# Expert outputs accumulated straight into the output tensor, with spare rows computed for padding slots

A Trainium2 kernel in raw Bass, reviewed for correctness before it was run.

## The reference

~~~python
import numpy as np
import jax
import jax.numpy as jnp
def _softmax(x, axis=-1):
    return jax.nn.softmax(x, axis=axis)
def _gelu(x):
    return jax.nn.gelu(x, approximate=True)
def _silu(x):
    return jax.nn.silu(x)
def _sigmoid(x):
    return jax.nn.sigmoid(x)
def _layernorm(x, axis=-1, eps=1e-05):
    m = jnp.mean(x, axis=axis, keepdims=True)
    v = jnp.var(x, axis=axis, keepdims=True)
    return (x - m) / jnp.sqrt(v + eps)
def _scatter_add(tgt, idx, src, axis=0):
    return tgt.at[idx].add(src)
def _segment_sum(src, seg, n):
    return jax.ops.segment_sum(src, seg, n)
kernel_name = 'mk_gps_d1_gnn_r8_33d41a'
def setup_inputs(seed: int=0):
    np.random.seed(seed)
    _w = jnp.asarray
    def _rec_inputs():
        import jax
        import jax.numpy as jnp
        _gk = jax.random.key(seed)
        x = -0.0003713 + 1 * jax.random.normal(jax.random.fold_in(_gk, 1), (6250, 256), jnp.float32)
        src = jax.random.randint(jax.random.fold_in(_gk, 2), (100000,), 0, 6250, jnp.int32)
        dst = jax.random.randint(jax.random.fold_in(_gk, 3), (100000,), 0, 6250, jnp.int32)
        _o = jnp.argsort(dst, stable=True)
        src = src[_o]
        dst = dst[_o]
        return (x, src, dst)
    x, src, dst = _rec_inputs()
    def _L0_gnn_setup():
        import jax, jax.numpy as jnp
        import numpy as np
        N = 6250
        E = 100000
        DIN = 256
        DOUT = 256
        key = jax.random.key(seed)
        k1, k2, k3, k4 = jax.random.split(key, 4)
        x = jax.random.normal(k1, (N, DIN), dtype=jnp.float32)
        src = jax.random.randint(k2, (E,), 0, N, dtype=jnp.int32)
        dst = jax.random.randint(k3, (E,), 0, N, dtype=jnp.int32)
        edge_index = jnp.stack([src, dst])
        gain = 1.414
        limit = gain * np.sqrt(6.0 / (DIN + DOUT))
        W = jax.random.uniform(k4, (DIN, DOUT), dtype=jnp.float32, minval=-limit, maxval=limit)
        return {'x': x, 'W': W, 'edge_index': edge_index}
    _L0_gnn_all = _L0_gnn_setup()
    _L0_gnn_in = {k: v for k, v in _L0_gnn_all.items() if k in ('W',)}
    del _L0_gnn_all
    def _L0_mix_setup():
        import jax, jax.numpy as jnp
        import numpy as np
        D_MODEL = 256
        NUM_HEADS = 8
        DEPTH = D_MODEL // NUM_HEADS
        B, L = (32, 512)
        def _feature_map(x):
            return jax.nn.elu(x) + 1.0
        key = jax.random.key(seed)
        ks = jax.random.split(key, 9)
        sc = 1.0 / np.sqrt(D_MODEL)
        return {'x': jax.random.normal(ks[0], (B, L, D_MODEL), dtype=jnp.float32), 'wq': jax.random.normal(ks[1], (D_MODEL, D_MODEL), dtype=jnp.float32) * sc, 'bq': jnp.zeros((D_MODEL,), dtype=jnp.float32), 'wk': jax.random.normal(ks[2], (D_MODEL, D_MODEL), dtype=jnp.float32) * sc, 'bk': jnp.zeros((D_MODEL,), dtype=jnp.float32), 'wv': jax.random.normal(ks[3], (D_MODEL, D_MODEL), dtype=jnp.float32) * sc, 'bv': jnp.zeros((D_MODEL,), dtype=jnp.float32), 'wo': jax.random.normal(ks[4], (D_MODEL, D_MODEL), dtype=jnp.float32) * sc, 'bo': jnp.zeros((D_MODEL,), dtype=jnp.float32)}
    _L0_mix_all = _L0_mix_setup()
    _L0_mix_in = {k: v for k, v in _L0_mix_all.items() if k in ('wq', 'bq', 'wk', 'bk', 'wv', 'bv', 'wo', 'bo')}
    del _L0_mix_all
    def _L0_ffn_setup():
        import jax, jax.numpy as jnp
        import numpy as np
        TOP_K = 2
        LN_EPS = 1e-05
        key = jax.random.key(seed)
        ks = jax.random.split(key, 8)
        B, S, D, E, H = (16, 1024, 256, 8, 1024)
        x = jax.random.normal(ks[0], (B, S, D), dtype=jnp.float32)
        Wr = jax.random.normal(ks[1], (D, E), dtype=jnp.float32) * 0.1
        br = jnp.zeros((E,), dtype=jnp.float32)
        ln_g = jnp.ones((E, D), dtype=jnp.float32)
        ln_b = jnp.zeros((E, D), dtype=jnp.float32)
        W1 = jax.random.normal(ks[2], (E, D, H), dtype=jnp.float32) * (1.0 / np.sqrt(D))
        b1 = jnp.zeros((E, H), dtype=jnp.float32)
        W2 = jax.random.normal(ks[3], (E, H, D), dtype=jnp.float32) * (1.0 / np.sqrt(H))
        b2 = jnp.zeros((E, D), dtype=jnp.float32)
        return {'x': x, 'Wr': Wr, 'br': br, 'ln_g': ln_g, 'ln_b': ln_b, 'W1': W1, 'b1': b1, 'W2': W2, 'b2': b2}
    _L0_ffn_all = _L0_ffn_setup()
    _L0_ffn_in = {k: v for k, v in _L0_ffn_all.items() if k in ('Wr', 'br', 'ln_g', 'ln_b', 'W1', 'b1', 'W2', 'b2')}
    del _L0_ffn_all
    return {'x': x, 'src': src, 'dst': dst, 'L0_gnn_W': _L0_gnn_in['W'], 'L0_mix_wq': _L0_mix_in['wq'], 'L0_mix_bq': _L0_mix_in['bq'], 'L0_mix_wk': _L0_mix_in['wk'], 'L0_mix_bk': _L0_mix_in['bk'], 'L0_mix_wv': _L0_mix_in['wv'], 'L0_mix_bv': _L0_mix_in['bv'], 'L0_mix_wo': _L0_mix_in['wo'], 'L0_mix_bo': _L0_mix_in['bo'], 'L0_ffn_Wr': _L0_ffn_in['Wr'], 'L0_ffn_br': _L0_ffn_in['br'], 'L0_ffn_ln_g': _L0_ffn_in['ln_g'], 'L0_ffn_ln_b': _L0_ffn_in['ln_b'], 'L0_ffn_W1': _L0_ffn_in['W1'], 'L0_ffn_b1': _L0_ffn_in['b1'], 'L0_ffn_W2': _L0_ffn_in['W2'], 'L0_ffn_b2': _L0_ffn_in['b2']}
def reference(x, src, dst, L0_gnn_W, L0_mix_wq, L0_mix_bq, L0_mix_wk, L0_mix_bk, L0_mix_wv, L0_mix_bv, L0_mix_wo, L0_mix_bo, L0_ffn_Wr, L0_ffn_br, L0_ffn_ln_g, L0_ffn_ln_b, L0_ffn_W1, L0_ffn_b1, L0_ffn_W2, L0_ffn_b2):
    import jax
    import jax.numpy as jnp
    def _L0_gnn_ref(x, W, edge_index):
        import jax, jax.numpy as jnp
        import numpy as np
        N = 6250
        E = 100000
        DIN = 256
        DOUT = 256
        h = x @ W
        n = h.shape[0]
        src, dst = (edge_index[0], edge_index[1])
        mask = (src != dst).astype(h.dtype)
        loops = jnp.arange(n, dtype=src.dtype)
        fsrc = jnp.concatenate([src, loops])
        fdst = jnp.concatenate([dst, loops])
        w_cnt = jnp.concatenate([mask, jnp.ones(n, h.dtype)])
        deg = jax.ops.segment_sum(w_cnt, fdst, num_segments=n)
        dinv = jnp.where(deg > 0, jax.lax.rsqrt(deg), 0.0)
        edge_weight = dinv[fsrc] * dinv[fdst] * w_cnt
        out = jax.ops.segment_sum(edge_weight[:, None] * h[fdst], fsrc, num_segments=n)
        return out
    def _L0_mix_ref(x, wq, bq, wk, bk, wv, bv, wo, bo):
        import jax, jax.numpy as jnp
        import numpy as np
        D_MODEL = 256
        NUM_HEADS = 8
        DEPTH = D_MODEL // NUM_HEADS
        B, L = (32, 512)
        def _feature_map(x):
            return jax.nn.elu(x) + 1.0
        b, l, _ = x.shape
        q = (x @ wq + bq).reshape(b, l, NUM_HEADS, DEPTH)
        k = (x @ wk + bk).reshape(b, l, NUM_HEADS, DEPTH)
        v = (x @ wv + bv).reshape(b, l, NUM_HEADS, DEPTH)
        q = _feature_map(q)
        k = _feature_map(k)
        kv = jnp.einsum('blhd,blhe->bhde', k, v)
        k_sum = jnp.sum(k, axis=1)
        qkv = jnp.einsum('blhd,bhde->blhe', q, kv)
        normalizer = jnp.einsum('blhd,bhd->blh', q, k_sum) + 1e-06
        out = qkv / normalizer[..., None]
        out = out.reshape(b, l, D_MODEL)
        return out @ wo + bo
    def _L0_ffn_ref(x, Wr, br, ln_g, ln_b, W1, b1, W2, b2):
        import jax, jax.numpy as jnp
        import numpy as np
        TOP_K = 2
        LN_EPS = 1e-05
        B, S, D = x.shape
        N = B * S
        xt = x.reshape(N, D)
        logits = xt @ Wr + br
        probs = jax.nn.softmax(logits, axis=-1)
        top_p, top_idx = jax.lax.top_k(probs, TOP_K)
        weights = top_p / top_p.sum(axis=-1, keepdims=True)
        mu = xt.mean(axis=-1, keepdims=True)
        var = ((xt - mu) ** 2).mean(axis=-1, keepdims=True)
        xn = (xt - mu) * jax.lax.rsqrt(var + LN_EPS)
        xe = xn[None, :, :] * ln_g[:, None, :] + ln_b[:, None, :]
        h = jax.nn.gelu(jnp.einsum('end,edh->enh', xe, W1) + b1[:, None, :], approximate=False)
        y = jnp.einsum('enh,ehd->end', h, W2) + b2[:, None, :]
        y_tok = jnp.transpose(y, (1, 0, 2))
        sel = jnp.take_along_axis(y_tok, top_idx[:, :, None], axis=1)
        out = (weights[:, :, None] * sel).sum(axis=1)
        return out.reshape(B, S, D)
    edge_index = jnp.stack([src, dst])
    xn = _layernorm(x, axis=-1)
    x = x + _L0_gnn_ref(xn, L0_gnn_W, edge_index) + _L0_mix_ref(xn[None], L0_mix_wq, L0_mix_bq, L0_mix_wk, L0_mix_bk, L0_mix_wv, L0_mix_bv, L0_mix_wo, L0_mix_bo)[0]
    x = x + _L0_ffn_ref(_layernorm(x, axis=-1)[None], L0_ffn_Wr, L0_ffn_br, L0_ffn_ln_g, L0_ffn_ln_b, L0_ffn_W1, L0_ffn_b1, L0_ffn_W2, L0_ffn_b2)[0]
    return x
_drawn_inputs = setup_inputs
def setup_inputs(seed=0):
    import zlib
    import numpy as np
    out = dict(_drawn_inputs(seed))
    spreads = {'L0_mix_bq': (0.0, 0.8),
     'L0_mix_bk': (0.0, 0.8),
     'L0_mix_bv': (0.0, 0.1),
     'L0_mix_bo': (0.0, 0.1),
     'L0_ffn_br': (0.0, 0.1),
     'L0_ffn_ln_g': (1.0, 0.2),
     'L0_ffn_ln_b': (0.0, 0.1),
     'L0_ffn_b1': (0.0, 0.1),
     'L0_ffn_b2': (0.0, 0.1)}
    factors = {'L0_mix_wq': 3.548}
    for name, (base, spread) in spreads.items():
        noise = np.random.default_rng([zlib.crc32(name.encode()), seed]).standard_normal(out[name].shape)
        drawn = base * np.exp(spread * noise) if base else spread * noise
        out[name] = jnp.asarray(drawn.astype(out[name].dtype))
    for name, factor in factors.items():
        out[name] = (out[name] * factor).astype(out[name].dtype)
    return out
~~~

## The kernel before

This version passed the check below.

Parts that the change does not touch are left out, as marked.

~~~python
import concourse.bass as bass
from concourse import mybir
from contextlib import ExitStack
F32, BF16, I32, I16 = mybir.dt.float32, mybir.dt.bfloat16, mybir.dt.int32, mybir.dt.int16
ALU = mybir.AluOpType
ACT = mybir.ActivationFunctionType
AX = mybir.AxisListType
P = 128
N_NODES = 6250
D = 256
KD = D // P
NT = -(-N_NODES // P)
LAST = N_NODES - (NT - 1) * P
N_EDGES = 100000
DEPTH = 32
LN_EPS = 1e-5
EC = 784
FULL = N_EDGES // P
REST = N_EDGES - FULL * P
TPARTS, TPART = 7, NT // 7
HB = EC // NT
GT = 2
GN = GT * P
NGR = -(-NT // GT)
NBK = NGR + 1
ROW = 4
SORTN = 864
GSTEPS = 9
NG = SORTN // (8 * GSTEPS)
GV = 8 * GSTEPS
GR = GV // ROW
RPC = P // ROW
CODE = 13
MASK = (1 << 2 * CODE) - 1
FLAG = 0x40000000
PAD = NGR * GN
UNROLL = 4
BATCHES = 4
NROWS = SORTN // ROW
ROWS_MAX = (N_EDGES + (ROW - 1) * NGR * P) // ROW
CHUNKS_MAX = (ROWS_MAX + (RPC - 1) * NGR) // RPC
STEPS = -(-CHUNKS_MAX // (BATCHES * UNROLL))
CHUNKS = STEPS * BATCHES * UNROLL
CG = 8
CPAD = CG * P
E = 8
TOPK = 2
H = 1024
KH = H // P
ST = (N_NODES * TOPK - E) // P + E
SLOTS = ST * P
LGROUPS = [range(a, b) for a, b in zip((0, 6, 16, 32), (6, 16, 32, NT))]
NPAIR = (NT + 1) // 2
PICKS = TOPK * NT
PC = 14
assert EC % NT == 0 and SORTN % (8 * GSTEPS) == 0 and NT % 4 == 1 and ST % 2 == 1
CT_DVE = 14
HG = 4
# ... lines 59 to 64 left out
class Chain:
    def __init__(self, eng, sem):
        self.eng, self.sem, self.count = eng, sem, 0
    def add(self, ins):
        self.count += 1
        return ins.then_inc(self.sem, 1)
    def sync(self):
        self.eng.wait_ge(self.sem, self.count)
    def link(self, ins):
        self.add(ins)
        self.sync()
def when(eng, tick, sem, value):
    if not isinstance(value, int):
# ... lines 78 to 88 left out
        body(t, t % slots)
def gps_layer(nc, x, src, dst, src_rest, dst_rest, gnn_w, wq, bq, wkv, bkv, wo, bo,
              wr, br, ln_gT, ln_bT, w1, b1, w2, b2, out):
    ctx = ExitStack()
    with ctx:
        def sb(name, words, dt=F32):
            return ctx.enter_context(nc.sbuf_tensor(name, [P, words], dt))
        def sem(name):
            return ctx.enter_context(nc.semaphore(name))
        def dram(name, shape, dt):
            return nc.dram_tensor(name, shape, dt, kind="Internal").ap()
        table = dram("table", [(NT + 2) * P, D], F32)
        edge_rows = dram("edge_rows", [CPAD * RPC, ROW], I32)
        chunk_groups = dram("chunk_groups", [CPAD // UNROLL], I32)
        token_x = dram("token_x", [NT * P, D], F32)
        sums = dram("sums", [(NT + 1) * P, D], F32)
        gates = dram("gates", [(PICKS + 1) * P, 1], F32)
        slot_experts = dram("slot_experts", [P], I32)
        W1A = sb("W1A", E * KD * H)
        W2A = sb("W2A", E * KH * D)
        ACC = sb("ACC", (NT + 1) * D)
        CONST = sb("CONST", 4 * P)
        SMALL = sb("SMALL", 27 * 50)
        BIG = sb("BIG", 5650)
        S1, S2 = KD * NT * P, NT * D
        def piece(area, at, n, dt=F32):
            words = n if dt in (F32, I32) else (n + 1) // 2
            ap = area[:, at:at + words]
            return ap if dt == F32 else ap.bitcast(dt)
        def grid(area, at, a, b, dt=F32):
            return piece(area, at, a * b, dt).rearrange("p (a b) -> p a b", b=b)
        ident, iota, tri, ones = (CONST[:, k * P:(k + 1) * P] for k in range(4))
        acc = grid(ACC, 0, NT + 1, D)
        def small(k, n=NT, dt=F32):
            return piece(SMALL, 50 * k, n, dt)
        rstd, nmr, mask, dinv, junk = (small(k) for k in range(5))
        gate0, gate1 = small(5), small(6)
        bqc, pcol = small(9, KD), piece(SMALL, 452, 1)
        g_s, b_s = grid(SMALL, 454, KD, E), grid(SMALL, 470, KD, E)
        col = [small(k, 50) for k in range(10, 24)]
# ... lines 129 to 162 left out
        NF = SORTN - EC
# ... lines 164 to 168 left out
        NH = P // DEPTH
# ... lines 170 to 177 left out
        G = [grid(BIG, UNROLL * D * s, UNROLL, D) for s in range(BATCHES)]
        dst_T, lo_neg = piece(W2A, S2, CHUNKS, I32), piece(W2A, S2 + CHUNKS, CHUNKS)
        OH = [grid(area, at, UNROLL, GN) for area, at in ((BIG, 4098), (W2A, S2 + 2 * CHUNKS))]
        group_row = W2A[0:1, S2 + 2976:S2 + 2976 + CPAD // UNROLL].bitcast(I32)
        iota2 = piece(W2A, S2 + 3232, GN)
        NE = NT * E
        R0 = KD * H * 4 + E * D
        logits, pick0, pick1, both, tmp, rank, totals, runs = (grid(W1A, R0 + NE * k, NT, E) for k in range(8))
        xs2 = [grid(BIG, 512 * s, 2, D) for s in range(4)]
        x2T = [grid(BIG, 2048 + 512 * s, 2 * KD, P) for s in range(4)]
        wr_s, br_s = grid(BIG, 5448, KD, E), piece(BIG, 5464, E)
        stats2 = grid(BIG, 5150, NT, 6)
        expert_m8 = grid(BIG, 4192, NT, E)
        exp_tot, exp_tiles, exp_base, slot_e, exp_i = (piece(BIG, 4592 + 16 * k, E) for k in range(5))
        expI = piece(BIG, 4680, E, I32)
        pc_digits = grid(BIG, 0, P, PC, BF16)
        pc_at = [grid(BIG, 896 * (1 + s), P, PC, BF16) for s in range(2)]
        pc_tile = [grid(BIG, 2688 + 736 * s, ST, PC, BF16) for s in range(2)]
        pc_tokens = [grid(W1A, R0 + 8 * NE + 1472 * s, 2 * ST, PC, BF16) for s in range(2)]
        slotI, digitI = piece(BIG, 4900, PICKS, I32), piece(BIG, 5000, PICKS, I32)
        slot_at, slot_tile, pick_col = (piece(BIG, 5100 + 50 * k, PICKS, BF16) for k in range(3))
        row_1, dump_row, dump_pick = piece(BIG, 5250, 1), piece(BIG, 5251, 1), piece(BIG, 5252, 1)
        zero_row = BIG[0:1, 5260:5260 + ST].bitcast(BF16)
        row_f, tok_f, unused, unused_at, pick_f = (piece(BIG, 1600 + 110 * k, ST) for k in range(5))
        gates_T = BIG[0:NT, 5376:5376 + TOPK * P]
        slot_token, slot_row, slot_pick = piece(SMALL, 700, ST, I32), piece(SMALL, 0, ST, I32), piece(SMALL, 490, ST, I32)
        slot_eI = piece(BIG, 4690, 1, I32)
        b1_s = piece(SMALL, 600, E * KH)
        w1_buf = [grid(W1A, KD * H * s, KD, H) for s in range(4)]
        b2_all = piece(W1A, KD * H * 4, E * D)
        x_in = [piece(area, at + 256 * s, D) for area, at in ((BIG, 0), (SMALL, 820)) for s in range(2)]
        x_inT = [grid(BIG, 512 + 256 * s, KD, P) for s in range(2)]
        hidT = [grid(BIG, 3072 + H * s, KH, P) for s in range(2)]
        y_out = [piece(BIG, 5120, D), piece(BIG, 5376, D)]
        y_plain, slot_gate = piece(BIG, 1024, D), piece(BIG, 1280, ST)
        expert_row = tri[0:1, 0:P].bitcast(I32)
        B = [ctx.enter_context(nc.psum_tensor(f"B{k}", [P, 512], F32)) for k in range(8)]
        tk_v, tk_a, tk_t, tk_g, tk_s = (sem(n) for n in ("tk_v", "tk_a", "tk_t", "tk_g", "tk_s"))
        dve_steps, act_steps, pool_steps = sem("dve_steps"), sem("act_steps"), sem("pool_steps")
        consts_ready = sem("consts_ready")
        pads_set = sem("pads_set")
# ... lines 219 to 241 left out
            [[sem(f"gath{s}_{k}") for k in range(UNROLL // 2)] for s in range(BATCHES)], sem("onehot_ready"), sem("seg"), sem("added"))
        w1_in, w2_in, lnb_in, b2_in = [sem(f"w1_in{s}") for s in range(4)], sem("w2_in"), sem("lnb_in"), sem("b2_in")
        router_in, norm2_ready = sem("router_in"), sem("norm2_ready")
        x2T_ps, x2T_ready, logit_ps = sem("x2T_ps"), sem("x2T_ready"), sem("logit_ps")
        res_ready, pc_rows = sem("res_ready"), sem("pc_rows")
        pick_ready, gap_ready, gap_exp, ranks_ps, places_ready = (
            sem("pick_ready"), sem("gap_ready"), sem("gap_exp"), sem("ranks_ps"), sem("places_ready"))
        slot_e_ready, slot_e_out, slot_e_in = sem("slot_e_ready"), sem("slot_e_out"), sem("slot_e_in")
        xs_ready, xs_out = sem("xs_ready"), [sem(f"xs_out{s}") for s in range(4)]
        pc_ready, pc_used, tokens_ps, slots_ready, zero_ready = sem("pc_ready"), sem("pc_used"), sem("tokens_ps"), sem("slots_ready"), sem("zero_ready")
        gates_ready, gates_T_ps, gates_T_ready, gates_out = sem("gates_ready"), sem("gates_T_ps"), sem("gates_T_ready"), sem("gates_out")
        rows_known, gate_in, sums_set = sem("rows_known"), [sem(f"gate_in{s}") for s in range(4)], sem("sums_set")
        xs_in, xsT_ps, xsT_ready = [sem(f"xs_in{s}") for s in range(4)], sem("xsT_ps"), sem("xsT_ready")
        hid_ps, hid_ready = sem("hid_ps"), sem("hid_ready")
        y_ps, y_free, y_ready, y_sent = sem("y_ps"), sem("y_free"), sem("y_ready"), [sem("y_sent0"), sem("y_sent1")]
        o_sent = sem("o_sent")
        block = ctx.enter_context(nc.Block())
        @block.sync
        def _(sp):
            sp.dma_start(srcI[:, 0:FULL], src).then_inc(edges_in, 16)
            sp.dma_start(dstI[:, 0:FULL], dst).then_inc(edges_in, 16)
            sp.wait_ge(pads_set, 1)
            with nc.allow_non_contiguous_dma(reason="one edge per partition"):
                sp.dma_start(srcI[0:REST, FULL:FULL + 1], src_rest).then_inc(edges_in, 16)
                sp.dma_start(dstI[0:REST, FULL:FULL + 1], dst_rest).then_inc(edges_in, 16)
            sp.dma_start(bias_in3[:, 0:2 * D], bkv.to_broadcast([3, 2 * D])).then_inc(bias3_in, 16)
            sp.dma_start(bias_in3[:, 2 * D:3 * D], bo.to_broadcast([3, D])).then_inc(bias3_in, 16)
            sp.dma_start(xr[:, 0:NT - 1, :], x[0:(NT - 1) * P, :].rearrange("(t p) d -> p t d", p=P)).then_inc(x_in_s, 16)
            sp.dma_start(xr[0:LAST, NT - 1, :], x[(NT - 1) * P:N_NODES, :]).then_inc(x_in_s, 16)
            sp.dma_start(wkv_s, wkv.rearrange("(k p) n -> p k n", p=P)).then_inc(weights_in, 16)
            sp.dma_start(gw_s, gnn_w.rearrange("(k p) n -> p k n", p=P)).then_inc(weights_in, 16)
# ... lines 273 to 283 left out
            for k in range(TPARTS):
                sp.wait_ge(table_ready, k + 1)
                ts_ = slice(k * TPART, (k + 1) * TPART)
                sp.dma_start(table[0:NT * P, :].rearrange("(t p) d -> p t d", p=P)[:, ts_, :], acc[:, ts_, :]).then_inc(table_out, 16)
            sp.dma_start(wo_s, wo.rearrange("(k p) n -> p k n", p=P)).then_inc(wo_in, 16)
            for s in range(2):
# ... lines 290 to 313 left out
            sp.wait_ge(slot_e_out, 16)
            sp.dma_start(expert_row, slot_experts.rearrange("(o p) -> o p", o=1)).then_inc(slot_e_in, 16)
            sp.wait_ge(slot_e_in, 16)
            def expert_of(t):
                return nc.sync.value_load(expert_row[0:1, bass.ds(t, 1)], min_val=0, max_val=E - 1)
            def load_w1(t, s):
                e = expert_of(t)
                when(sp, tk_s, hid_ps, t - 3)
                sp.dma_start(w1_buf[s], w1[bass.ds(e, 1), :, :].rearrange("o (k p) n -> p (o k) n", p=P)).then_inc(w1_in[s], 16)
            for t in range(4):
                load_w1(t, t)
            sp.wait_ge(gates_T_ready, 1)
            sp.dma_start(gates[0:PICKS * P, :].rearrange("(c t p) o -> t c (p o)", c=TOPK, t=NT),
                         gates_T.rearrange("t (c p) -> t c p", c=TOPK)).then_inc(gates_out, 16)
            sp.wait_ge(res_ready, 1)
            sp.dma_start(sums.rearrange("(t p) d -> p t d", p=P), acc).then_inc(sums_set, 16)
            with sp.Fori(1, ST // 4) as i:
                for s in range(4):
                    load_w1(i * 4 + s, s)
            load_w1(ST - 1, 0)
            sp.wait_ge(y_sent[0], 16 * (ST // 2 + 1))
            sp.wait_ge(y_sent[1], 16 * (ST // 2))
            sp.dma_start(out.rearrange("(p a) d -> p (a d)", p=125), sums[0:N_NODES, :].rearrange("(p a) d -> p (a d)", p=125)
                         ).then_inc(o_sent, 16)
            sp.wait_ge(o_sent, 16)
        @block.gpsimd
        def _(pool):
            ch = Chain(pool, pool_steps)
            ch.add(pool.memset(zeros, 0.0))
            ch.sync()
            pool.sem_inc(consts_ready, 1)
            ch.add(pool.memset(ident, 0.0))
            ch.add(pool.memset(tri, 1.0))
            ch.add(pool.memset(ones, 1.0))
            ch.add(pool.memset(mask, 1.0))
            ch.add(pool.iota(iota, pattern=[[1, P]], base=0, channel_multiplier=0, allow_small_or_imprecise_dtypes=True))
            ch.add(pool.iota(pcol, pattern=[[0, 1]], base=0, channel_multiplier=1, allow_small_or_imprecise_dtypes=True))
            ch.add(pool.iota(junk, pattern=[[0, NT]], base=SLOTS, channel_multiplier=1, allow_small_or_imprecise_dtypes=True))
            ch.sync()
            ch.add(pool.affine_select(out=ident, in_=ident, compare_op=ALU.not_equal, fill=1.0, base=0,
                                      pattern=[[-1, P]], channel_multiplier=1))
            ch.add(pool.affine_select(out=tri, in_=tri, compare_op=ALU.is_gt, fill=0.0, base=0,
                                      pattern=[[1, P]], channel_multiplier=-1))
            ch.add(pool.affine_select(out=mask[:, NT - 1:NT], in_=mask[:, NT - 1:NT], compare_op=ALU.is_ge, fill=0.0,
                                      base=LAST - 1, pattern=[[0, 1]], channel_multiplier=-1))
            ch.sync()
            pool.sem_inc(consts_ready, 1)
            ch.add(pool.memset(ones_b, 1.0))
            for k in range(3):
                ch.add(pool.tensor_scalar(bias_pick[k], pcol[0:3, :], float(k), None, ALU.is_equal, ALU.bypass))
            pool.wait_ge(bias3_in, 32)
            rest = bias_in3
            for k in range(3):
                ch.link(pool.tensor_copy(bias_parts[k], rest))
                if k < 2:
                    ch.link(pool.tensor_tensor(bias_rest, rest, bias_parts[k], ALU.subtract))
                    rest = bias_rest
            for k in range(3):
# ... lines 372 to 375 left out
            pool.wait_ge(offsets_ready, 1)
            ch.link(pool.iota(row_no, pattern=[[1, NROWS]], base=0, channel_multiplier=0, allow_small_or_imprecise_dtypes=True))
            ch.link(pool.tensor_scalar(row_place, row_no, col[7][:, 0:1], None, ALU.add, ALU.bypass))
            for g in range(1, NBK):
                ch.link(pool.tensor_scalar(row_step[g % 2], row_no, col[4][:, g:g + 1], col[3][:, g:g + 1], ALU.is_ge, ALU.mult))
                ch.link(pool.tensor_tensor(row_place, row_place, row_step[g % 2], ALU.add))
            ch.link(pool.tensor_copy(row_all, row_place))
            pool.sem_inc(rows_ready, 1)
            pool.wait_ge(cleared_edges, 16)
            def scatter_group(g, s):
                when(pool, tk_g, stage_ready, g + 1)
                for j in range(GR):
                    pool.indirect_dma_start(edge_rows, bass.IndirectOffsetOnAxis(ap=row_at[s][:, j:j + 1], axis=0),
                                            stage_raw[s][:, ROW * j:ROW * (j + 1)], None).then_inc(scat[s], 16)
            with pool.Fori(0, NG // 2) as i:
# ... lines 391 to 394 left out
            for c in range(CHUNKS):
                h, u = c // UNROLL % BATCHES, c % UNROLL
                if u % 2 == 0 and c >= BATCHES * UNROLL:
                    pool.wait_ge(seg, c - BATCHES * UNROLL + 2)
                pool.indirect_dma_start(G[h][:, u, :], None, table,
                                        bass.IndirectOffsetOnAxis(ap=dst_T[:, c:c + 1], axis=0)).then_inc(gath[h][u // 2], 16)
            for s in range(4):
                pool.wait_ge(xs_out[s], 16 * ((NPAIR + 3 - s) // 4))
            def gather_x(t):
                if t >= 4:
                    pool.wait_ge(xsT_ps, t - 3)
                pool.indirect_dma_start(x_in[t % 4], None, token_x,
                                        bass.IndirectOffsetOnAxis(ap=slot_token[:, t:t + 1], axis=0)).then_inc(xs_in[t % 4], 16)
            def gather_gate(t):
                pool.indirect_dma_start(slot_gate[:, t:t + 1], None, gates,
                                        bass.IndirectOffsetOnAxis(ap=slot_pick[:, t:t + 1], axis=0)).then_inc(gate_in[t % 4], 16)
            def scatter_y(t):
                pool.wait_ge(y_ready, t + 1)
                if t >= 1:
                    pool.wait_ge(y_sent[(t - 1) % 2], 16 * ((t + 1) // 2))
                pool.indirect_dma_start(sums, bass.IndirectOffsetOnAxis(ap=slot_row[:, t:t + 1], axis=0),
                                        y_out[t % 2], None, compute_op=ALU.add).then_inc(y_sent[t % 2], 16)
            pool.wait_ge(slots_ready, 1)
            for t in range(4):
                gather_x(t)
            pool.wait_ge(rows_known, 1)
            pool.wait_ge(gates_out, 32)
            for t in range(3):
                gather_gate(t)
            gather_x(4)
            pool.wait_ge(sums_set, 16)
            for t in range(ST):
                scatter_y(t)
                if t + 3 < ST:
                    gather_gate(t + 3)
                if t + 5 < ST:
                    gather_x(t + 5)
        @block.vector
        def _(dve):
            ch = Chain(dve, dve_steps)
            def tt(o, a, b, op):
                return dve.tensor_tensor(o, a, b, op)
            def ts(o, a, s1, op0, s2=None, op1=ALU.bypass):
                return dve.tensor_scalar(o, a, s1, s2, op0, op1)
            def scan(o, a):
                return dve.tensor_tensor_scan(o, ones[:, 0:a.shape[1]], a, 0.0, ALU.mult, ALU.add)
            ch.add(dve.memset(xr[:, NT - 1, :], 0.0))
            ch.add(dve.memset(srcI[:, FULL:EC], PAD))
            ch.add(dve.memset(dstI[:, FULL:EC], PAD))
            ch.sync()
            dve.sem_inc(pads_set, 1)
            dve.wait_ge(edges_in, 64)
# ... lines 447 to 449 left out
            ch.add(ts(workI[:, 0:EC], packed, MASK, ALU.bitwise_xor, FLAG, ALU.bitwise_or))
            ch.sync()
            ch.link(ts(packed, srcI, GN.bit_length() - 1, ALU.logical_shift_right))
            ch.add(dve.tensor_copy(group_of, packed))
            ch.add(ts(sign_bias, iota[:, CT_DVE:NGR + 1], -1.0, ALU.mult, 0.5, ALU.add))
            ch.sync()
            dve.sem_inc(group_of_ready, 1)
            ch.link(tt(packed, srcI, dstI, ALU.is_equal))
            ch.link(ts(srcI, dstI, 7, ALU.logical_shift_right))
            ch.add(dve.tensor_copy(hi_of, srcI))
            ch.link(ts(dstI, dstI, P - 1, ALU.bitwise_and))
            ch.link(dve.scalar_tensor_tensor(out=lo_of, in0=packed, scalar=float(2 * P), in1=dstI, op0=ALU.mult, op1=ALU.add))
            cnt, need, nrow, off_step, rs, nch, cb, off, t0 = col[0:9]
            nI = small(19, 50, I32)
            with dve.Fori(0, CT_DVE // 7) as i:
                for u in range(7):
                    t = i * 7 + u
                    dve.tensor_scalar(eq_scratch[u % 2], group_of, iota[:, bass.ds(t, 1)], None, ALU.is_equal, ALU.add,
                                      accum_out=cnt[:, bass.ds(t, 1)])
                    if u != 0:
                        dve.drain()
            dve.wait_ge(signs_ready, 1)
            ch.link(tt(cnt[:, CT_DVE:NGR], signs[:, 0:NGR - CT_DVE], signs[:, 1:NGR - CT_DVE + 1], ALU.subtract))
            ch.link(ts(cnt[:, CT_DVE:NGR], cnt[:, CT_DVE:NGR], 0.5, ALU.mult))
            ch.link(ts(nI[:, 0:NGR], cnt[:, 0:NGR], float(ROW - 1), ALU.add))
# ... lines 475 to 519 left out
            def onehots(t, s):
# ... lines 521 to 523 left out
                tt(oh_lo[s], digits, lo, ALU.is_equal)
                tt(oh_hi[s], digits[:, 0:NT, :], hi, ALU.is_equal).then_inc(oh_ready, 1)
            def sort_group(g, s, first, hist):
                for u in range(GSTEPS):
# ... lines 528 to 728 left out
            for k, (top, pick) in enumerate(((best, pick0), (second, pick1))):
# ... lines 730 to 732 left out
                ch.link(dve.tensor_reduce(which, tmp, axis=AX.X, op=ALU.min))
                ch.link(tt(pick, expert_m8, which.unsqueeze(2).to_broadcast(full), ALU.is_equal))
                if k == 0:
                    ch.link(dve.scalar_tensor_tensor(out=logits, in0=pick, scalar=-3e38, in1=logits, op0=ALU.mult, op1=ALU.add))
            ch.link(tt(both, pick0, pick1, ALU.add))
            ch.link(tt(both, both, mask.unsqueeze(2).to_broadcast(full), ALU.mult))
            dve.sem_inc(pick_ready, 1)
            ch.link(tt(second, second, best, ALU.subtract))
            dve.sem_inc(gap_ready, 1)
            dve.wait_ge(ranks_ps, 1)
            fl = lambda a: a.rearrange("p t e -> p (t e)")
            ch.add(dve.tensor_copy(fl(rank), B[2][:, 0:NE]))
            ch.add(dve.tensor_copy(fl(totals), B[3][:, 0:NE]))
            ch.sync()
            for e in range(E):
                ch.add(scan(runs[:, :, e], totals[:, :, e]))
            ch.sync()
            ch.link(dve.tensor_copy(exp_tot, runs[:, NT - 1, :]))
            ch.add(tt(runs, runs, totals, ALU.subtract))
            ch.sync()
            ch.link(tt(rank, rank, runs, ALU.add))
            ch.link(ts(expI, exp_tot, float(P - 1), ALU.add))
            ch.link(ts(expI, expI, 7, ALU.logical_shift_right))
            ch.link(dve.tensor_copy(exp_tiles, expI))
            ch.link(scan(exp_i, exp_tiles))
            ch.link(tt(exp_base, exp_i, exp_tiles, ALU.subtract))
            ch.link(ts(slot_e[:, 0:E - 1], exp_i[:, 0:E - 1], pcol, ALU.is_le))
            ch.link(dve.reduce_sum(exp_tot[:, 0:1], slot_e[:, 0:E - 1], axis=AX.X))
            ch.link(dve.tensor_copy(slot_eI, exp_tot[:, 0:1]))
            dve.sem_inc(slot_e_ready, 1)
            ch.link(ts(exp_base, exp_base, float(P), ALU.mult))
            ch.link(tt(rank, rank, exp_base.unsqueeze(1).to_broadcast(full), ALU.add))
            inv = col[12][:, 0:NT]
            ch.link(ts(inv, mask, -1.0, ALU.mult, 1.0, ALU.add))
            ch.link(tt(junk, junk, inv, ALU.mult))
            for c, pick in enumerate((pick0, pick1)):
                pf = col[13][:, 0:NT]
                ch.link(tt(tmp, rank, pick, ALU.mult))
                ch.link(dve.tensor_reduce(pf, tmp, axis=AX.X, op=ALU.add))
                ch.link(tt(pf, pf, mask, ALU.mult))
                ch.link(tt(pf, pf, junk, ALU.add))
                if c:
                    ch.link(dve.scalar_tensor_tensor(out=pf, in0=inv, scalar=float(P), in1=pf, op0=ALU.mult, op1=ALU.add))
                ch.link(dve.tensor_copy(slotI[:, c * NT:(c + 1) * NT], pf))
            for s in range(4):
                dve.wait_ge(xs_out[s], 16 * ((NPAIR + 3 - s) // 4))
            ch.add(dve.tensor_copy(pick_col, iota[:, 0:PICKS]))
            ch.add(ts(row_1, pcol, 1.0, ALU.add))
            ch.add(ts(dump_row, pcol, float(NT * P + 1), ALU.add))
            ch.add(ts(dump_pick, pcol, float(PICKS * P + 1), ALU.add))
            ch.add(dve.memset(zero_row, 0.0))
            ch.sync()
            dve.sem_inc(zero_ready, 1)
            ch.add(ts(digitI, slotI, P - 1, ALU.bitwise_and))
            ch.add(dve.tensor_copy(pc_digits, iota.unsqueeze(2).to_broadcast([P, P, PC])))
            ch.sync()
            ch.link(dve.tensor_copy(slot_at, digitI))
            ch.link(ts(digitI, slotI, 7, ALU.logical_shift_right))
            ch.link(dve.tensor_copy(slot_tile, digitI))
            def slot_digits(g, s):
                def cols(a, rows):
                    return a[:, bass.ds(g * PC, PC)].unsqueeze(1).to_broadcast([P, rows, PC])
                when(dve, tk_v, pc_used, g - 1)
                tt(pc_at[s], pc_digits, cols(slot_at, P), ALU.is_equal)
                tt(pc_tile[s], pc_digits[:, 0:ST, :], cols(slot_tile, ST), ALU.is_equal)
                dve.drain()
                dve.sem_inc(pc_ready, 1)
# ... lines 800 to 806 left out
            ch.link(ts(gate0, gate1, 1.0, ALU.add))
            ch.link(dve.reciprocal(gate0, gate0))
            ch.link(tt(gate1, gate1, gate0, ALU.mult))
            dve.sem_inc(gates_ready, 1)
            dve.wait_ge(tokens_ps, 1)
            ch.link(ts(row_f, B[5][:, 0:ST], float(P), ALU.mult))
            ch.link(tt(row_f, row_f, B[5][:, ST:2 * ST], ALU.add))
            ch.add(ts(tok_f, row_f, float(NT * P + 1), ALU.is_ge, -float(NT * P), ALU.mult))
            ch.add(ts(unused, row_f, 0.0, ALU.is_equal))
            ch.add(ts(pick_f, row_f, -1.0, ALU.add))
            ch.sync()
            ch.link(tt(tok_f, tok_f, pick_f, ALU.add))
            ch.link(ts(row_f, tok_f, 0.0, ALU.max))
            ch.link(dve.tensor_copy(slot_token, row_f))
            dve.sem_inc(slots_ready, 1)
            ch.add(dve.scalar_tensor_tensor(out=tok_f, in0=unused, scalar=dump_row, in1=tok_f, op0=ALU.mult, op1=ALU.add))
            ch.add(dve.scalar_tensor_tensor(out=pick_f, in0=unused, scalar=dump_pick, in1=pick_f, op0=ALU.mult, op1=ALU.add))
            ch.sync()
            ch.add(dve.tensor_copy(slot_row, tok_f))
            ch.add(dve.tensor_copy(slot_pick, pick_f))
            ch.sync()
            dve.sem_inc(rows_known, 1)
            dve.wait_ge(gates_T_ps, 1)
            dve.tensor_copy(gates_T, B[6][0:NT, 0:TOPK * P]).then_inc(gates_T_ready, 1)
            def expert_of(t):
                return nc.vector.value_load(expert_row[0:1, bass.ds(t, 1)], min_val=0, max_val=E - 1)
            def inputs(t, s):
                e = expert_of(t)
                when(dve, tk_v, xsT_ps, t + 1)
                when(dve, tk_v, hid_ps, t - 1)
                for k in range(KD):
                    last = ts(x_inT[s][:, k, :], B[6][:, s * D + k * P:s * D + (k + 1) * P], g_s[:, k, bass.ds(e, 1)], ALU.mult,
                              b_s[:, k, bass.ds(e, 1)], ALU.add)
                last.then_inc(xsT_ready, 1)
            def outputs(t, s):
                e = expert_of(t)
                when(dve, tk_v, y_ps, t + 1)
                tt(y_plain, B[7][:, 0:D], b2_all[:, bass.ds(e * D, D)], ALU.add).then_inc(y_free, 1)
                dve.drain()
                when(dve, tk_v, gate_in[s], (t - s) * 4 + 16)
                when(dve, tk_v, y_sent[s % 2], (t - s % 2) * 8)
                ts(y_out[s % 2], y_plain, slot_gate[:, bass.ds(t, 1)], ALU.mult).then_inc(y_ready, 1)
                dve.drain()
            def step(t, s):
                if not isinstance(t, int) or t + 2 < ST:
                    inputs(t + 2, s % 2)
                outputs(t, s)
            dve.wait_ge(slot_e_in, 16)
            dve.wait_ge(lnb_in, 48)
            dve.wait_ge(b2_in, 16)
            inputs(0, 0)
            inputs(1, 1)
            for t in range(4):
                step(t, t)
            with dve.Fori(1, ST // 4 - 1) as i:
                for s in range(4):
                    step(i * 4 + s, s)
            for t in range(ST - 5, ST):
                step(t, t % 4)
        @block.scalar
        def _(act):
            ch = Chain(act, act_steps)
            def cp(o, i, fn=ACT.Copy, **kw):
                return nc.scalar.activation(o, i, fn, **kw)
            act.wait_ge(group_of_ready, 1)
            for k in range(NGR - CT_DVE + 1):
                cp(sign_scratch[k % 2], group_of, ACT.Sign, bias=sign_bias[:, k:k + 1], accum_out=signs[:, k:k + 1])
                if k:
# ... lines 875 to 901 left out
            def features_queries(t):
                when(act, tk_a, hq_ready, t + 1)
                cp(acc[:, bass.ds(t, 1), :].rearrange("p o d -> p (o d)"), B[2][:, 0:D])
                for g in range(KD):
                    last = cp(q_all[:, g, bass.ds(t * P, P)], B[2][:, D + g * P:D + (g + 1) * P], ACT.Identity,
# ... lines 907 to 992 left out
            for g in range(PICKS // PC):
                act.wait_ge(pc_ready, 2 * g + 1)
                if g >= 2:
                    act.wait_ge(pc_used, g - 1)
                cp(pc_tokens[g % 2][:, ST:2 * ST, :], pc_tile[g % 2], scale=row_1).then_inc(pc_rows, 1)
            act.wait_ge(lnb_in, 48)
            act.wait_ge(slot_e_in, 16)
# ... lines 1000 to 1015 left out
        def _(pe):
# ... lines 1017 to 1019 left out
            mm(B[6][:, 0:NBK], tri, col[2][:, 0:NBK], start=True, stop=True)
            mm(B[6][:, 64:64 + NBK], ones, col[2][:, 0:NBK], start=True, stop=True).then_inc(prefix_ready, 1)
            pe.wait_ge(bias3_ready, 1)
            pe.wait_ge(weights_in, 64)
# ... lines 1024 to 1078 left out
            mm(B[4][:, 0:P + 1], zeros[:, 0:P], zeros[:, 0:P + 1], start=False, stop=True)
            mm(B[5][:, 0:NT], zb[:, 0:P], zb[:, 0:NT], start=False, stop=True).then_inc(sums_done, 1)
            pe.wait_ge(cgroup_ready, 1)
            nc.tensor.transpose(B[6][0:CG, 128:256], col[10][:, 0:CG], ident).then_inc(cgroup_T, 1)
# ... lines 1083 to 1164 left out
            mm(B[2][:, 0:NE], tri, flat, start=True, stop=True)
            mm(B[3][:, 0:NE], ones, flat, start=True, stop=True).then_inc(ranks_ps, 1)
            pe.wait_ge(zero_ready, 1)
            mm(B[5][:, 0:2 * ST], zero_row[:, 0:P], zero_row[:, 0:2 * ST], start=True, stop=False)
            for g in range(PICKS // PC):
                pe.wait_ge(pc_ready, 2 * g + 2)
                pe.wait_ge(pc_rows, g + 1)
                for c in range(PC):
                    last = mm(B[5][:, 0:2 * ST], pc_at[g % 2][:, :, c], pc_tokens[g % 2][:, :, c], start=False, stop=False)
                last.then_inc(pc_used, 1)
            mm(B[5][:, 0:2 * ST], zero_row[:, 0:P], zero_row[:, 0:2 * ST], start=False, stop=True).then_inc(tokens_ps, 1)
            pe.wait_ge(gates_ready, 1)
            for c, gate in enumerate((gate0, gate1)):
# ... lines 1178 to 1190 left out
            def first_product(t, s4):
# ... lines 1192 to 1195 left out
                for c in range(KH):
                    for k in range(KD):
                        last = mm(B[2 * s + c // 4][:, c % 4 * P:(c % 4 + 1) * P], w1_buf[s4][:, k, c * P:(c + 1) * P],
                                  x_inT[s][:, k, :], start=k == 0, stop=k == KD - 1)
                last.then_inc(hid_ps, 1)
            def second_product(t, s):
                e = expert_of(t)
                when(pe, tk_t, y_free, t)
                when(pe, tk_t, hid_ready, t + 1)
                for k in range(KH):
                    last = mm(B[7][:, 0:D], hidT[s][:, k, :], W2A[:, bass.ds(e * (KH * D) + k * D, D)],
                              start=k == 0, stop=k == KH - 1)
                last.then_inc(y_ps, 1)
            def step(t, s):
                if not isinstance(t, int) or t + 1 < ST:
                    first_product(t + 1, (s + 1) % 4)
                if not isinstance(t, int) or t + 2 < ST:
                    inputs(t + 2, (s + 2) % 4)
                second_product(t, s % 2)
            pe.wait_ge(gates_T_ready, 1)
            inputs(0, 0)
            first_product(0, 0)
            inputs(1, 1)
            step(0, 0)
            with pe.Fori(0, ST // 4 - 1) as i:
                for u in range(4):
                    step(i * 4 + 1 + u, (1 + u) % 4)
            for t in range(ST - 4, ST):
                step(t, t % 4)
def kernel(x, src, dst, L0_gnn_W, L0_mix_wq, L0_mix_bq, L0_mix_wk, L0_mix_bk, L0_mix_wv, L0_mix_bv, L0_mix_wo,
           L0_mix_bo, L0_ffn_Wr, L0_ffn_br, L0_ffn_ln_g, L0_ffn_ln_b, L0_ffn_W1, L0_ffn_b1, L0_ffn_W2, L0_ffn_b2):
    import numpy as np
    import concourse.bacc as bacc
    from concourse.bass_utils import run_bass_kernel_spmd
    src, dst = np.asarray(src), np.asarray(dst)
    n = P * FULL
    arrays = {
        "x": x, "src": src[:n].reshape(P, FULL), "dst": dst[:n].reshape(P, FULL),
        "src_rest": src[n:].reshape(REST, 1), "dst_rest": dst[n:].reshape(REST, 1),
        "gnn_w": L0_gnn_W, "wq": L0_mix_wq, "bq": np.asarray(L0_mix_bq).reshape(KD, P).T,
        "wkv": np.concatenate([np.asarray(L0_mix_wk), np.asarray(L0_mix_wv)], axis=1),
        "bkv": np.concatenate([np.asarray(L0_mix_bk), np.asarray(L0_mix_bv)]).reshape(1, 2 * D),
        "wo": L0_mix_wo, "bo": np.asarray(L0_mix_bo).reshape(1, D), "wr": L0_ffn_Wr,
# ... lines 1239 to 1243 left out
    args = [nc.dram_tensor(k, a.shape, mybir.dt.from_np(a.dtype), kind="ExternalInput").ap() for k, a in arrays.items()]
    out = nc.dram_tensor("out_dram", (N_NODES, D), F32, kind="ExternalOutput").ap()
# ... lines 1246 to 1249 left out
~~~

## The change

The change drops the DRAM buffer `sums` and its final copy to `out`. The residual is written to `out` directly, and the expert results are scatter-added there. `out` has no dump rows, so each padding slot gets a real row to which it adds zero. In an expert's last tile that row is a low-numbered one missing from the tile's ascending token list, found by counting with a small matmul, so no row repeats within one scatter. The computation sits between the preparation of the first two tiles and the main expert loop.

~~~diff
--- before.py
+++ after.py
@@ -100,9 +100,8 @@
         table = dram("table", [(NT + 2) * P, D], F32)
         edge_rows = dram("edge_rows", [CPAD * RPC, ROW], I32)
         chunk_groups = dram("chunk_groups", [CPAD // UNROLL], I32)
         token_x = dram("token_x", [NT * P, D], F32)
-        sums = dram("sums", [(NT + 1) * P, D], F32)
         gates = dram("gates", [(PICKS + 1) * P, 1], F32)
         slot_experts = dram("slot_experts", [P], I32)
         W1A = sb("W1A", E * KD * H)
         W2A = sb("W2A", E * KH * D)
@@ -195,12 +194,17 @@
         pc_tile = [grid(BIG, 2688 + 736 * s, ST, PC, BF16) for s in range(2)]
         pc_tokens = [grid(W1A, R0 + 8 * NE + 1472 * s, 2 * ST, PC, BF16) for s in range(2)]
         slotI, digitI = piece(BIG, 4900, PICKS, I32), piece(BIG, 5000, PICKS, I32)
         slot_at, slot_tile, pick_col = (piece(BIG, 5100 + 50 * k, PICKS, BF16) for k in range(3))
-        row_1, dump_row, dump_pick = piece(BIG, 5250, 1), piece(BIG, 5251, 1), piece(BIG, 5252, 1)
+        row_1, dump_pick = piece(BIG, 5250, 1), piece(BIG, 5252, 1)
         zero_row = BIG[0:1, 5260:5260 + ST].bitcast(BF16)
         row_f, tok_f, unused, unused_at, pick_f = (piece(BIG, 1600 + 110 * k, ST) for k in range(5))
         gates_T = BIG[0:NT, 5376:5376 + TOPK * P]
+        last_of, last_end = grid(BIG, 2150, E, ST), piece(BIG, 3000, E)
+        spare_f, slots_1, offset_f = (piece(BIG, 3010 + 110 * k, ST) for k in range(3))
+        offset_of, before_of = piece(BIG, 3350, E), piece(BIG, 3360, E)
+        reached = grid(BIG, 3370, E, P, BF16)
+        ones_2 = piece(BIG, 3890, 2, BF16)
         slot_token, slot_row, slot_pick = piece(SMALL, 700, ST, I32), piece(SMALL, 0, ST, I32), piece(SMALL, 490, ST, I32)
         slot_eI = piece(BIG, 4690, 1, I32)
         b1_s = piece(SMALL, 600, E * KH)
         w1_buf = [grid(W1A, KD * H * s, KD, H) for s in range(4)]
@@ -253,9 +257,9 @@
         rows_known, gate_in, sums_set = sem("rows_known"), [sem(f"gate_in{s}") for s in range(4)], sem("sums_set")
         xs_in, xsT_ps, xsT_ready = [sem(f"xs_in{s}") for s in range(4)], sem("xsT_ps"), sem("xsT_ready")
         hid_ps, hid_ready = sem("hid_ps"), sem("hid_ready")
         y_ps, y_free, y_ready, y_sent = sem("y_ps"), sem("y_free"), sem("y_ready"), [sem("y_sent0"), sem("y_sent1")]
-        o_sent = sem("o_sent")
+        spare_ready, spare_ps, picks_known = sem("spare_ready"), sem("spare_ps"), sem("picks_known")
         block = ctx.enter_context(nc.Block())
         @block.sync
         def _(sp):
             sp.dma_start(srcI[:, 0:FULL], src).then_inc(edges_in, 16)
@@ -325,18 +329,16 @@
             sp.wait_ge(gates_T_ready, 1)
             sp.dma_start(gates[0:PICKS * P, :].rearrange("(c t p) o -> t c (p o)", c=TOPK, t=NT),
                          gates_T.rearrange("t (c p) -> t c p", c=TOPK)).then_inc(gates_out, 16)
             sp.wait_ge(res_ready, 1)
-            sp.dma_start(sums.rearrange("(t p) d -> p t d", p=P), acc).then_inc(sums_set, 16)
+            sp.dma_start(out[0:(NT - 1) * P, :].rearrange("(t p) d -> p t d", p=P), acc[:, 0:NT - 1, :]).then_inc(sums_set, 16)
+            sp.dma_start(out[(NT - 1) * P:N_NODES, :], acc[0:LAST, NT - 1, :]).then_inc(sums_set, 16)
             with sp.Fori(1, ST // 4) as i:
                 for s in range(4):
                     load_w1(i * 4 + s, s)
             load_w1(ST - 1, 0)
             sp.wait_ge(y_sent[0], 16 * (ST // 2 + 1))
             sp.wait_ge(y_sent[1], 16 * (ST // 2))
-            sp.dma_start(out.rearrange("(p a) d -> p (a d)", p=125), sums[0:N_NODES, :].rearrange("(p a) d -> p (a d)", p=125)
-                         ).then_inc(o_sent, 16)
-            sp.wait_ge(o_sent, 16)
         @block.gpsimd
         def _(pool):
             ch = Chain(pool, pool_steps)
             ch.add(pool.memset(zeros, 0.0))
@@ -411,19 +413,20 @@
             def scatter_y(t):
                 pool.wait_ge(y_ready, t + 1)
                 if t >= 1:
                     pool.wait_ge(y_sent[(t - 1) % 2], 16 * ((t + 1) // 2))
-                pool.indirect_dma_start(sums, bass.IndirectOffsetOnAxis(ap=slot_row[:, t:t + 1], axis=0),
+                pool.indirect_dma_start(out, bass.IndirectOffsetOnAxis(ap=slot_row[:, t:t + 1], axis=0),
                                         y_out[t % 2], None, compute_op=ALU.add).then_inc(y_sent[t % 2], 16)
             pool.wait_ge(slots_ready, 1)
             for t in range(4):
                 gather_x(t)
-            pool.wait_ge(rows_known, 1)
+            pool.wait_ge(picks_known, 1)
             pool.wait_ge(gates_out, 32)
             for t in range(3):
                 gather_gate(t)
             gather_x(4)
-            pool.wait_ge(sums_set, 16)
+            pool.wait_ge(rows_known, 1)
+            pool.wait_ge(sums_set, 32)
             for t in range(ST):
                 scatter_y(t)
                 if t + 3 < ST:
                     gather_gate(t + 3)
@@ -777,9 +780,8 @@
             for s in range(4):
                 dve.wait_ge(xs_out[s], 16 * ((NPAIR + 3 - s) // 4))
             ch.add(dve.tensor_copy(pick_col, iota[:, 0:PICKS]))
             ch.add(ts(row_1, pcol, 1.0, ALU.add))
-            ch.add(ts(dump_row, pcol, float(NT * P + 1), ALU.add))
             ch.add(ts(dump_pick, pcol, float(PICKS * P + 1), ALU.add))
             ch.add(dve.memset(zero_row, 0.0))
             ch.sync()
             dve.sem_inc(zero_ready, 1)
@@ -818,15 +820,12 @@
             ch.link(tt(tok_f, tok_f, pick_f, ALU.add))
             ch.link(ts(row_f, tok_f, 0.0, ALU.max))
             ch.link(dve.tensor_copy(slot_token, row_f))
             dve.sem_inc(slots_ready, 1)
-            ch.add(dve.scalar_tensor_tensor(out=tok_f, in0=unused, scalar=dump_row, in1=tok_f, op0=ALU.mult, op1=ALU.add))
             ch.add(dve.scalar_tensor_tensor(out=pick_f, in0=unused, scalar=dump_pick, in1=pick_f, op0=ALU.mult, op1=ALU.add))
             ch.sync()
-            ch.add(dve.tensor_copy(slot_row, tok_f))
-            ch.add(dve.tensor_copy(slot_pick, pick_f))
-            ch.sync()
-            dve.sem_inc(rows_known, 1)
+            ch.link(dve.tensor_copy(slot_pick, pick_f))
+            dve.sem_inc(picks_known, 1)
             dve.wait_ge(gates_T_ps, 1)
             dve.tensor_copy(gates_T, B[6][0:NT, 0:TOPK * P]).then_inc(gates_T_ready, 1)
             def expert_of(t):
                 return nc.vector.value_load(expert_row[0:1, bass.ds(t, 1)], min_val=0, max_val=E - 1)
@@ -855,8 +854,36 @@
             dve.wait_ge(lnb_in, 48)
             dve.wait_ge(b2_in, 16)
             inputs(0, 0)
             inputs(1, 1)
+            ch.add(dve.scalar_tensor_tensor(out=offset_f, in0=unused, scalar=float(NT * P), in1=row_f, op0=ALU.mult, op1=ALU.add))
+            ch.add(ts(slots_1, iota[:, 0:ST], 1.0, ALU.add))
+            ch.add(ts(last_end, exp_tiles, 0.0, ALU.is_gt))
+            ch.add(dve.memset(ones_2, 1.0))
+            ch.sync()
+            ch.add(ts(offset_f, offset_f, pcol, ALU.subtract))
+            ch.add(tt(last_end, last_end, exp_i, ALU.mult))
+            ch.sync()
+            for e in range(E):
+                ch.add(dve.scalar_tensor_tensor(out=last_of[:, e, :], in0=slots_1, scalar=last_end[:, e:e + 1], in1=offset_f,
+                                                op0=ALU.is_equal, op1=ALU.mult))
+            ch.sync()
+            ch.link(dve.tensor_reduce(offset_of, last_of, axis=AX.X, op=ALU.add))
+            for e in range(E):
+                ch.add(ts(reached[:, e, :], iota, offset_of[:, e:e + 1], ALU.is_ge))
+            ch.sync()
+            dve.sem_inc(spare_ready, 1)
+            dve.wait_ge(spare_ps, 1)
+            ch.link(dve.tensor_copy(before_of, B[5][:, 0:2 * E:2]))
+            for e in range(E):
+                ch.add(ts(last_of[:, e, :], slots_1, last_end[:, e:e + 1], ALU.is_equal, before_of[:, e:e + 1], ALU.mult))
+            ch.sync()
+            ch.link(dve.tensor_reduce(spare_f, last_of.rearrange("p e t -> p t e"), axis=AX.X, op=ALU.add))
+            ch.link(ts(spare_f, spare_f, pcol, ALU.add))
+            ch.link(tt(spare_f, spare_f, unused, ALU.mult))
+            ch.link(tt(spare_f, spare_f, row_f, ALU.add))
+            ch.link(dve.tensor_copy(slot_row, spare_f))
+            dve.sem_inc(rows_known, 1)
             for t in range(4):
                 step(t, t)
             with dve.Fori(1, ST // 4 - 1) as i:
                 for s in range(4):
@@ -1215,8 +1242,12 @@
             pe.wait_ge(gates_T_ready, 1)
             inputs(0, 0)
             first_product(0, 0)
             inputs(1, 1)
+            pe.wait_ge(spare_ready, 1)
+            for e in range(E):
+                last = mm(B[5][:, 2 * e:2 * e + 2], reached[:, e, :], ones_2, start=True, stop=True)
+            last.then_inc(spare_ps, 1)
             step(0, 0)
             with pe.Fori(0, ST // 4 - 1) as i:
                 for u in range(4):
                     step(i * 4 + 1 + u, (1 + u) % 4)
~~~

## The check

The check is the build for the chip, then a run in the instruction-level simulator with its race detector on. The run must end, and the outputs must be finite and agree with the reference within bounds. The ways it can end:

A. it passes
B. a data race: two accesses to the same memory (SBUF, PSUM or DRAM) that nothing orders, a PSUM bank conflict among them
C. a semaphore race: a wait that different increments can meet, or an increment or clear that is not ordered with a wait and can change what the wait sees
D. deadlock or hang: instructions wait on each other for ever, whether the build finds the cycle, the simulator stops, or the run times out
E. NaN or inf turns up in an output or on the way
F. wrong values: finite, but they differ from the reference by more than the check allows
G. a read of memory that was never written or still holds another tile's data, or an access out of bounds
H. the build refuses the kernel: no space, an operand or instruction that the hardware rules do not allow, or a check of the builder such as low-precision accumulation
I. the chip stops the program with an error

## The review, before the run

**Spare-row arithmetic.** Tokens within an expert ascend, so `offset_f` is token − p for used slots. For padding it is 6272 − p, at least 6145. `reached` compares offsets with 0..127, and the matmul counts offsets ≤ i. So p + `before_of` is the p-th missing row, distinct from the tile's tokens and from other padding rows. It is at most 254, inside 6250. Wholly unused tiles match no `last_end` and get row p. Empty experts have `last_end` 0, which never equals `slots_1` ≥ 1. Sound.

**Zero contribution.** Padding still uses `dump_pick`, as in the passing version. `slot_pick` is ready before `picks_known`.

**DRAM order.** Two residual DMAs raise `sums_set` to 32, and the pool waits for 32 before the first scatter. Scatters are serialized by `y_sent[(t - 1) % 2]`: t=1 needs 16 on sem 0, t=2 needs 16 on sem 1, t=3 needs 32 on sem 0. With ST = 105, the final sync waits of 16·53 and 16·52 match. Safe.

**Deadlock.** PE reaches `pe.wait_ge(spare_ready, 1)` after `inputs(1, 1)`. DVE reaches its spare section after its own `inputs(1, 1)`, and the matmuls then release `spare_ps`. Pool needs `rows_known` only before scattering. There is no cycle.

**PSUM.** `B[5]` columns 0..15 are written after `spare_ready`, so after DVE read the token sums. DVE reads them after `spare_ps`. Expert products shown use `B[0..3]` and `B[7]`; transposes use `B[6]`. The eight single-matmul groups have disjoint columns and accumulate nothing. Safe.

**SBUF overlap in `BIG`.** This deserves the least trust. Live buffers in the expert phase include:
- `x_in` 0..511, `x_inT` 512..1023, `y_plain` 1024..1279, `slot_gate` 1280..1384.
- `hidT[0]` at `3072 + H * s`, with KH·P = 1024 words: 3072..4095.
- `hidT[1]`: 4096..5119.

The new pieces are:
- `last_of` 2150..2989 and `last_end` 3000..3007: clear.
- `spare_f` 3010..3114: its tail from 3072 lies in `hidT[0]`.
- `slots_1` 3120..3224, `offset_f` 3230..3334, `offset_of` 3350, `before_of` 3360, `reached` 3370..3881, `ones_2` 3890: all inside `hidT[0]`.

PE issues `first_product(0, 0)` before it waits for `spare_ready`, and its last matmul raises `hid_ps` to 1. ScalarE then applies the activation and fills `hidT[0]` for tile 0. Its hidden loop is in omitted, unchanged lines, so it cannot wait on the new semaphores. The needed `xsT_ready` comes from DVE's `inputs(0, 0)`, before the spare section.

So ScalarE's write of 3072..4095 is concurrent with DVE writing `offset_f`, `slots_1`, `reached` and `spare_f`, and with PE reading `reached` and `ones_2`. Nothing orders either pair. For example, `hidT[0][:, 1, :]` covers 3200..3327 and `offset_f` covers 3230..3334.

The damage would go both ways. Activations can corrupt the offsets and counts, and DVE's late `spare_f` and `before_of` writes can corrupt tile 0's hidden values before `second_product(0, 0)`. The detector should report the race before the output comparison.

`hidT[1]` is protected. `exp_tiles` (4608) and `exp_i` (4656) lie inside it, but they are read before `spare_ready`, and `first_product(1)` comes after PE's wait. Tile 0 has no such guard.

**Other reuse.** `pc_at` and `pc_tile` share these words earlier, and `tokens_ps` closes those reads. `slot_row` is rewritten in SMALL after its old tenants are finished.

**dtypes.** The 0/1 values are exact in bf16, the counts accumulate in fp32, and `ones_2` is one word. Fine.

Chances: A 5%, B 87%, C 1%, D 1%, E 1%, F 3%, G 1%, H 1%, I 0%.

Forecast: B

## The result

The version failed with a data race.

~~~text
RaceCondition: Single-core race (core 0)
WRITE(BIG) without proper synchronization with prior op WRITE(BIG) which is Activation instruction #1987, but this WRITE is only synchronized with Activation instructions through #1984.
Prior Instruction I-9379 : ACT Activation out=[dt.float32@BIG_set+3328:[[5650, 128], [1, 128]]] in=[dt.float32@B0_set+256:[[512, 128], [1, 128]], dt.float32@SMALL_set:R[Activation_tmp_9377][[1350, 128], [1, 1]], 1, 0] func=ActivationFunctionType.Gelu 
Current Instruction I-7600 : DVE TensorScalarPtr out=[dt.float32@BIG_set+3230:[[5650, 128], [1, 105]]] in=[dt.float32@BIG_set+1820:[[5650, 128], [1, 105]], 6272, dt.float32@BIG_set+1600:[[5650, 128], [1, 105]]] op0=AluOpType.mult reverse0=False op1=AluOpType.add reverse1=False apply_transpose=False is_tensor_scalar_addr=False is_scalar_tensor_tensor=True is_tensor_tensor_scan=False negate_second_output=False  update:S[dve_steps]++1
~~~

## The repair

A later version passed the same check. Against the failing version:

~~~diff
--- before.py
+++ after.py
@@ -193,23 +193,23 @@
         pc_at = [grid(BIG, 896 * (1 + s), P, PC, BF16) for s in range(2)]
         pc_tile = [grid(BIG, 2688 + 736 * s, ST, PC, BF16) for s in range(2)]
         pc_tokens = [grid(W1A, R0 + 8 * NE + 1472 * s, 2 * ST, PC, BF16) for s in range(2)]
         slotI, digitI = piece(BIG, 4900, PICKS, I32), piece(BIG, 5000, PICKS, I32)
         slot_at, slot_tile, pick_col = (piece(BIG, 5100 + 50 * k, PICKS, BF16) for k in range(3))
         row_1, dump_pick = piece(BIG, 5250, 1), piece(BIG, 5252, 1)
         zero_row = BIG[0:1, 5260:5260 + ST].bitcast(BF16)
         row_f, tok_f, unused, unused_at, pick_f = (piece(BIG, 1600 + 110 * k, ST) for k in range(5))
         gates_T = BIG[0:NT, 5376:5376 + TOPK * P]
-        last_of, last_end = grid(BIG, 2150, E, ST), piece(BIG, 3000, E)
-        spare_f, slots_1, offset_f = (piece(BIG, 3010 + 110 * k, ST) for k in range(3))
-        offset_of, before_of = piece(BIG, 3350, E), piece(BIG, 3360, E)
-        reached = grid(BIG, 3370, E, P, BF16)
-        ones_2 = piece(BIG, 3890, 2, BF16)
+        last_of, last_end = grid(W1A, R0, E, ST), piece(W1A, R0 + 840, E)
+        spare_f, slots_1, offset_f = (piece(W1A, R0 + 850 + 110 * k, ST) for k in range(3))
+        offset_of, before_of = piece(W1A, R0 + 1180, E), piece(W1A, R0 + 1190, E)
+        reached = grid(W1A, R0 + 1200, E, P, BF16)
+        ones_2 = piece(W1A, R0 + 1720, 2, BF16)
         slot_token, slot_row, slot_pick = piece(SMALL, 700, ST, I32), piece(SMALL, 0, ST, I32), piece(SMALL, 490, ST, I32)
         slot_eI = piece(BIG, 4690, 1, I32)
         b1_s = piece(SMALL, 600, E * KH)
         w1_buf = [grid(W1A, KD * H * s, KD, H) for s in range(4)]
         b2_all = piece(W1A, KD * H * 4, E * D)
         x_in = [piece(area, at + 256 * s, D) for area, at in ((BIG, 0), (SMALL, 820)) for s in range(2)]
         x_inT = [grid(BIG, 512 + 256 * s, KD, P) for s in range(2)]
         hidT = [grid(BIG, 3072 + H * s, KH, P) for s in range(2)]
         y_out = [piece(BIG, 5120, D), piece(BIG, 5376, D)]
~~~

## Why

**The fault.** Two sets of lines give the same words of `BIG` to two uses that are live together. The hidden activations are `hidT = [grid(BIG, 3072 + H * s, KH, P) for s in range(2)]`. With H = 1024, `hidT[0]` is words 3072 to 4095, and its chunk c starts at 3072 + 128c.

The change adds `spare_f, slots_1, offset_f = (piece(BIG, 3010 + 110 * k, ST) for k in range(3))`. ST is 105, so `offset_f` is words 3230 to 3334. `slots_1`, `offset_of`, `before_of`, `reached`, `ones_2` and the end of `spare_f` also lie in `hidT[0]`.

**The order of events.** DVE runs `inputs(0, 0)` and `inputs(1, 1)`, then starts the spare-row section. PE runs `first_product(0, 0)`, whose last matmul raises `hid_ps`, and only later reaches `pe.wait_ge(spare_ready, 1)`. So tile 0's products can be activated into `hidT[0]` while DVE works on the spare rows. Between `inputs(1, 1)` and `spare_ready`, DVE has no wait on ScalarE.

**The message.** The DVE write is at `BIG_set+3230`, 105 words, from `BIG_set+1820` (`unused`, 1600 + 220), the constant 6272 (49 · 128) and `BIG_set+1600` (`row_f`). That is the section's first instruction, the one that writes `offset_f`.

The ACT write is a Gelu into `BIG_set+3328`, 128 words, from `B0_set+256`. It is chunk 2 of `hidT[0]`. The two share words 3328 to 3334.

The tile is 0. The next `first_product` is issued in PE's `step(0, 0)`, after the wait for `spare_ready`, which DVE raises only later in this section.

**The repair.** It changes only the addresses, to `W1A` from `R0` = 10240. The pieces now end at R0 + 1720. `w1_buf` covers 0 to 8191, `b2_all` covers 8192 to 10239, and `pc_tokens` starts at R0 + 3136, so none of them touches the new area.

The earlier tenants there, in the lines shown, are `logits`, `pick0`, `pick1`, `both` and part of `tmp`, from the routing stage. By the lines shown, DVE's uses of them are each a `ch.link`, which waits for the instruction to complete, and DVE passes `dve.wait_ge(ranks_ps, 1)`, for PE's reads of `both`, before the spare section.

The lines that move `spare_f`, `slots_1`, `offset_f`, `offset_of`, `before_of`, `reached` and `ones_2` remove the overlap. This cures the fault, because the two uses no longer share bytes. The line for `last_of` and `last_end` was not needed for it: they lay at 2150 to 2989 and 3000 to 3007, below `hidT[0]`.

No semaphore or wait was altered. The scatter into `out`, `sums_set` at 32, `picks_known` and the small matmul into `B[5]` are the same in the passing version.

A wait by DVE for tile 0's buffer to be free would not serve. The tile 0 values must stay in `hidT[0]` until `second_product(0, 0)`, which PE issues after its wait for `spare_ready`. DVE therefore cannot wait for that product before it raises `spare_ready`. Holding ScalarE back until the section is done was not tried.

**What is not settled.** ScalarE's expert loop is left out, so its exact waits are not seen. The message names one pair. The pairs with `slots_1`, `reached` and `spare_f`, and PE's reads of `reached`, follow from the addresses but were not reported. No comparison of the failing version's outputs is shown.

## On a chip

Yes, it can do harm, with results that depend on timing. The Trainium skill page "Trainium Architecture — The Big Picture" says that engines run in parallel and that unsynchronised access to the same memory is a real hazard. By the code, tile 0's activations could be overwritten, and so could the scratch from which the scatter rows in `slot_row` are computed; this was not run on a chip.

## The review in hindsight

The review was right in both letter and cause. The deciding step was to write out buffers of `BIG` live in the expert phase as word ranges and set the new pieces against them, which put `offset_f` at 3230 to 3334 inside `hidT[0]` at 3072 to 4095. The second step was to note that PE issues `first_product(0, 0)` before it waits for `spare_ready`, so nothing held ScalarE back for tile 0. It also separated this from `hidT[1]`, which the PE wait does protect, and the passing repair leaves `exp_tiles` and `exp_i` there.

Its example used chunk 1 of `hidT[0]`, words 3200 to 3327, while the tool named chunk 2 from 3328. Both overlap `offset_f`.

One claim was thinner than the rest: "`slot_row` is rewritten in SMALL after its old tenants are finished" quotes no line. The repair keeps `slot_row` there and passes.

## What to carry to other kernels

When new scratch is placed in a hand-packed area, write out the word range of every buffer live at the time the scratch is used, including those of other engines, and compare. Work moved into a pipeline's prologue can meet buffers that the pipeline has already begun to fill, so find the first instruction that lets another engine start and see whether it comes before the new section's wait. Where the pipeline's data must outlive the new section, look for separate space, and check that space's earlier and later users in the same way.
